# Cross-attention and a routed mixture-of-experts feed-forward layer in one kernel

A Trainium2 kernel in raw Bass, and a series of changes to it. Each change is traced through the code, then its result is given.

The kernel normalizes 1024 tokens (two batches of four 128-row tiles), attends them to a short context, adds the residual, and sends each token through one chosen expert of a mixture-of-experts layer. Each engine runs its own instruction stream inside one block. The Tensor engine does transposes and matmuls into eight PSUM banks, the Scalar and Vector engines normalize, take the softmax and copy banks out to SBUF, and the GPSIMD engine makes constants, inverse roots, and the indirect gathers and scatters. Tokens are ranked per expert with 0/1 matmuls, gathered into up to fifteen tiles of 128 rows, put through two expert layers, and scattered to the output. All order between engines comes from explicit semaphores, and the optional expert tiles sit under runtime `If` blocks.

## The inputs

The reference program's inputs, by name, type and shape:

~~~text
x: float32 [2, 512, 128]
ctx_1024: float32 [2, 77, 128]
L0_xattn_Wq: float32 [128, 128]
L0_xattn_bq: float32 [128]
L0_xattn_Wk: float32 [128, 128]
L0_xattn_bk: float32 [128]
L0_xattn_Wv: float32 [128, 128]
L0_xattn_bv: float32 [128]
L0_ffn_gate_w: float32 [128, 8]
L0_ffn_gate_b: float32 [8]
L0_ffn_w1: float32 [8, 128, 512]
L0_ffn_b1: float32 [8, 512]
L0_ffn_w2: float32 [8, 512, 128]
L0_ffn_b2: float32 [8, 128]
~~~

## The kernel

This version passes the check below.

~~~python
from contextlib import ExitStack
import concourse.bass as bass
from concourse import mybir
F32 = mybir.dt.float32
BF16 = mybir.dt.bfloat16
F16 = mybir.dt.float16
U32 = mybir.dt.uint32
I32 = mybir.dt.int32
ALU = mybir.AluOpType
ACT = mybir.ActivationFunctionType
AX_X = mybir.AxisListType.X
P = 128
EPS = 1e-5
LOG_TINY = -87.33654
BIG = 4096.0
def xattn_moe_kernel(nc, x, ctx_in, Wq, bq, Wk, bk, Wv, bv, gate_w, gate_b, w1, b1, w2, b2, out):
    B, SQ, D = x.shape
    SKV = ctx_in.shape[1]
    E, _, H = w1.shape
    N = B * SQ
    I = SQ // P
    T = B * I
    S = E - 1
    J = S + T
    C = H // P
    SCALE = 1.0 / float(D) ** 0.5
    EXT = D + E
    ROW = EXT + 2
    RING = 4
    NB2 = E * D // P
    assert D == P and H == C * P and SKV <= P and B == 2 and E == 8 and T == S + 1
    rows_dram = nc.dram_tensor("token_rows", [N, ROW], F32).ap()
    b2_dram = nc.dram_tensor("b2_parts", [3, E * D], BF16).ap()
    with ExitStack() as ctx:
        def sb(name, shape, dt=F32):
            return ctx.enter_context(nc.sbuf_tensor(name, shape, dt))
        def sem(name):
            return ctx.enter_context(nc.semaphore(name))
        bank = [ctx.enter_context(nc.psum_tensor(f"bank{i}", [P, 512], F32)) for i in range(8)]
        x_sb = sb("x_sb", [P, B, I, EXT])
        ctx_sb = sb("ctx_sb", [SKV, B, D])
        wq_sb, wk_sb, wv_sb = sb("wq_sb", [P, D]), sb("wk_sb", [P, D]), sb("wv_sb", [P, D])
        bq_sb, bk_sb, bv_sb = sb("bq_sb", [P, 1]), sb("bk_sb", [P, 1]), sb("bv_sb", [1, D])
        bv_col = sb("bv_col", [P, 1])
        gw_sb, gb_sb = sb("gw_sb", [P, E]), sb("gb_sb", [P, E])
        w1_sb = sb("w1_sb", [P, S, H])
        w2_sb = sb("w2_sb", [P, S, C, D])
        b1_sb, b1T = sb("b1_sb", [E * C, P]), sb("b1T", [P, E, C])
        w1_more, w2_more = sb("w1_more", [P, T, H]), sb("w2_more", [P, T, C, D])
        b1_more, b2_more = sb("b1_more", [P, T, C]), sb("b2_more", [3, T, D], BF16)
        b2_sb = sb("b2_sb", [P, NB2])
        ident = sb("ident", [P, P])
        centre = sb("centre", [P, P])
        before = sb("before", [P, P], BF16)
        ones_bf = sb("ones_bf", [P, P], BF16)
        ones_row = sb("ones_row", [1, P])
        half = sb("half", [P, I])
        lo_iota = sb("lo_iota", [P, P], F16)
        e_iota = sb("e_iota", [P, E])
        j_iota = sb("j_iota", [P, J])
        j_less_e = sb("j_less_e", [1, T, E])
        thr = sb("thr", [P, T])
        skip0 = sb("skip0", [1, T + 1, E], BF16)
        token = sb("token", [P, T])
        minus_e = sb("minus_e", [P, E + 1])
        warm = sb("warm", [1, 1])
        ctxT, wqT = sb("ctxT", [P, B, SKV]), sb("wqT", [P, P])
        kT = sb("kT", [P, B, SKV])
        score_w = sb("score_w", [P, B, SKV + E])
        bq_share = sb("bq_share", [P, 1])
        vT, v_sb = sb("vT", [P, B, SKV]), sb("v_sb", [SKV, B, EXT])
        stats, mv, varp, rstd = sb("stats", [P, T, 6]), sb("mv", [P, T, 2]), sb("varp", [P, T]), sb("rstd", [P, T])
        std = sb("std", [P, T])
        shift, mean_n = sb("shift", [P, T]), sb("mean_n", [P, T])
        xn, xT = sb("xn", [P, B, I, D]), sb("xT", [P, B, I, P])
        p_sb, pn_sb = sb("p_sb", [P, B, I, SKV]), sb("pn_sb", [P, B, I, SKV])
        smax, nsmax, ssum, sinv = (sb(n, [P, B, I]) for n in ("smax", "nsmax", "ssum", "sinv"))
        pT = sb("pT", [SKV, B, I, P])
        rows = sb("rows", [P, B, I, ROW])
        stats2, mv2, varp2, rstd2 = (sb("stats2", [P, T, 6]), sb("mv2", [P, T, 2]), sb("varp2", [P, T]),
                                     sb("rstd2", [P, T]))
        zr = sb("zr", [P, T, E])
        z, zd, ez = sb("z", [P, T, E]), sb("zd", [P, T, E]), sb("ez", [P, T, E])
        top, top_at = sb("top", [P, T, 8]), sb("top_at", [P, T, 8], U32)
        second, pick = sb("second", [P, T]), sb("pick", [P, T])
        first_best, weight, weighted = (sb(n, [P, T]) for n in ("first_best", "weight", "weighted"))
        esum, inv_esum = sb("esum", [P, T]), sb("inv_esum", [P, T])
        r3, f3 = sb("r3", [P, T, E]), sb("f3", [P, T, E])
        chosen = sb("chosen", [P, T + 1, E], BF16)
        ntile, first = sb("ntile", [P, E + 1]), sb("first", [P, E + 1])
        cmp8, cmpj = sb("cmp8", [P, E, T]), sb("cmpj", [1, T, E])
        expert_f = sb("expert_f", [1, T])
        table = sb("table", [1, T + 1], I32)
        rtok, lo, hi = sb("rtok", [P, T], I32), sb("lo", [P, T], I32), sb("hi", [P, T], I32)
        ftok, tile_of = sb("ftok", [P, T]), sb("tile_of", [P, T])
        own_tile, from_own = sb("own_tile", [P, T]), sb("from_own", [P, T])
        moved = sb("moved", [P, T])
        hit = sb("hit", [P, T, 2, J], F16)
        lo_hot = sb("lo_hot", [P, T, P], F16)
        src_row, dst_row = sb("src_row", [P, J], U32), sb("dst_row", [P, J], U32)
        emptyv = sb("emptyv", [P, J])
        part = sb("part", [P, 3, NB2], BF16)
        rest = sb("rest", [P, 2, NB2])
        b2_rows = sb("b2_rows", [3, E * D], BF16)
        gat = sb("gat", [P, J, ROW])
        xs, xsT = sb("xs", [P, 2, D]), sb("xsT", [P, 2, P])
        hT = sb("hT", [P, 2, C, P])
        y_sb = sb("y_sb", [P, J, D])
        x_loaded = [sem(f"x_loaded{b}") for b in range(B)]
        ctx_loaded, wq_loaded, wk_loaded, wv_loaded = (sem(n) for n in (
            "ctx_loaded", "wq_loaded", "wk_loaded", "wv_loaded"))
        bk_loaded, gate_loaded, experts_loaded, b1_loaded = (sem(n) for n in (
            "bk_loaded", "gate_loaded", "experts_loaded", "b1_loaded"))
        bq_loaded, gw_loaded, bv_col_loaded = sem("bq_loaded"), sem("gw_loaded"), sem("bv_col_loaded")
        b2_loaded, b2_stored, b2_ready = sem("b2_loaded"), sem("b2_stored"), sem("b2_ready")
        pool_chain, dve_chain = sem("pool_chain"), sem("dve_chain")
        ident_ready, consts_ready, centre_ready, ones_bf_ready, ones_row_ready, warm_ready = (sem(n) for n in (
            "ident_ready", "consts_ready", "centre_ready", "ones_bf_ready", "ones_row_ready", "warm_ready"))
        ctxT_ps, wqT_ps, kT_ps, sw_ps, vT_ps, v_ps, gwc_ps = (sem(n) for n in (
            "ctxT_ps", "wqT_ps", "kT_ps", "sw_ps", "vT_ps", "v_ps", "gwc_ps"))
        ctxT_ready, wqT_ready, kT_ready, gwc_ready, score_w_ready, vT_ready, v_ready = (sem(n) for n in (
            "ctxT_ready", "wqT_ready", "kT_ready", "gwc_ready", "score_w_ready", "vT_ready", "v_ready"))
        var_ready, rstd_ready, shift_ready = sem("var_ready"), sem("rstd_ready"), sem("shift_ready")
        act_xn_ready, dve_xn_ready, xT_ps, xT_ready = sem("act_xn_ready"), sem("dve_xn_ready"), sem("xT_ps"), sem("xT_ready")
        s_ps, max_ready, p_ready, pT_ps, pT_ready = (sem(n) for n in (
            "s_ps", "max_ready", "p_ready", "pT_ps", "pT_ready"))
        pn_ready, x1_ps, stats_ready = sem("pn_ready"), sem("x1_ps"), sem("stats_ready")
        xg_ready, x1_ready, zd_ready, ez_ready = (sem(n) for n in ("xg_ready", "x1_ready", "zd_ready", "ez_ready"))
        pick_ready, weight_ready, esum_ready = sem("pick_ready"), sem("weight_ready"), sem("esum_ready")
        lo_ready, pool_hot_ready, means_ready = sem("lo_ready"), sem("pool_hot_ready"), sem("means_ready")
        chosen_ready, rank_ps, hot_ready, slot_ps = (sem(n) for n in (
            "chosen_ready", "rank_ps", "hot_ready", "slot_ps"))
        parts_ready, rows_ready, rows_stored = sem("parts_ready"), sem("rows_ready"), sem("rows_stored")
        src_ready, dst_ready, table_ready = sem("src_ready"), sem("dst_ready"), sem("table_ready")
        gathered = [sem(f"gathered{k}") for k in range(RING)]
        more_loaded = [sem(f"more_loaded{k}") for k in range(T)]
        late_stored = [sem(f"late_stored{j}") for j in range(T, J)]
        xs_ready, xsT_ps, xsT_ready, y_ps, y_ready, y_stored = (sem(n) for n in (
            "xs_ready", "xsT_ps", "xsT_ready", "y_ps", "y_ready", "y_stored"))
        act_h_ps, act_h_ready, dve_h_ps, dve_h_ready = (sem(n) for n in (
            "act_h_ps", "act_h_ready", "dve_h_ps", "dve_h_ready"))
        x_dram = x.rearrange("b (p i) d -> b p i d", i=I)
        rows_store = rows_dram.rearrange("(b p i) c -> b p i c", b=B, i=I)
        out_dram = out.rearrange("b s d -> (b s) d")
        s_bank, pT_bank, xT_bank = [bank[0], bank[1]], [bank[2], bank[3]], [bank[6], bank[7]]
        def s_tile(b, i, n=SKV + E):
            return s_bank[b][:, i * (SKV + E):i * (SKV + E) + n]
        def x1_tile(b, i):
            return bank[4 + 2 * b + i // 2][:, (i % 2) * EXT:(i % 2 + 1) * EXT]
        def w1_of(j, c):
            return (w1_sb[:, j] if j < S else w1_more[:, j - S])[:, c * P:(c + 1) * P]
        def w2_of(j, c):
            return w2_sb[:, j, c, :] if j < S else w2_more[:, j - S, c, :]
        def b1_of(j, c):
            return b1T[:, j + 1, c:c + 1] if j < S else b1_more[:, j - S, c:c + 1]
        def b2_of(j):
            return b2_rows[:, (j + 1) * D:(j + 2) * D] if j < S else b2_more[:, j - S, :]
        xsT_bank = [bank[6], bank[0]]
        act_h_bank, dve_h_bank = [bank[4], bank[2]], [bank[5], bank[3]]
        y_bank = [bank[7], bank[1]]
        HALF = C // 2
        POOL_HOT = 3
        WARM = [24, 9, 0, 2, 6, 6, 0, 60, 36, 40, 4]
        def is_a_tile(eng, tiles, j):
            return eng.If(tiles > j)
        block = ctx.enter_context(nc.Block())
        @block.sync
        def _(sp):
            sp.dma_start(x_sb[:, 0, :, 0:D], x_dram[0]).then_inc(x_loaded[0], 16)
            sp.dma_start(ctx_sb[:, :, :], ctx_in.rearrange("b s d -> s b d")).then_inc(ctx_loaded, 16)
            sp.dma_start(wq_sb[:, :], Wq).then_inc(wq_loaded, 16)
            sp.dma_start(x_sb[:, 1, :, 0:D], x_dram[1]).then_inc(x_loaded[1], 16)
            sp.dma_start(bq_sb[:, :], bq.rearrange("(d a) -> d a", a=1)).then_inc(bq_loaded, 16)
            sp.dma_start(wv_sb[:, :], Wv).then_inc(wv_loaded, 16)
            sp.dma_start(bv_col[:, :], bv.rearrange("(d a) -> d a", a=1)).then_inc(bv_col_loaded, 16)
            sp.dma_start(bv_sb[:, :], bv.rearrange("(a d) -> a d", a=1)).then_inc(wv_loaded, 16)
            sp.dma_start(gb_sb[:, :], gate_b.rearrange("(a e) -> a e", a=1).to_broadcast([P, E])).then_inc(gate_loaded, 16)
            sp.dma_start(b2_sb[:, :], b2.rearrange("e d -> (e d)").rearrange("(p f) -> p f", p=P)).then_inc(b2_loaded, 16)
            sp.dma_start(b1_sb[:, :], b1.rearrange("e (c q) -> (e c) q", q=P)).then_inc(b1_loaded, 16)
            for lo_e, hi_e in ((1, E // 2), (E // 2, E)):
                sp.dma_start(w1_sb[:, lo_e - 1:hi_e - 1], w1[lo_e:hi_e].rearrange("e d h -> d e h")).then_inc(experts_loaded, 16)
                for e in range(lo_e, hi_e):
                    sp.dma_start(w2_sb[:, e - 1], w2[e].rearrange("(c p) d -> p c d", p=P)).then_inc(experts_loaded, 16)
            sp.wait_ge(parts_ready, 1)
            sp.dma_start(b2_dram.rearrange("j (p f) -> p j f", p=P), part[:, :, :]).then_inc(b2_stored, 16)
            sp.wait_ge(b2_stored, 16)
            sp.dma_start(b2_rows[:, :], b2_dram).then_inc(b2_ready, 16)
            for b in range(B):
                sp.wait_ge(x1_ready, 2 * (b + 1))
                sp.dma_start(rows_store[b][:, :, 0:EXT], rows[:, b, :, 0:EXT]).then_inc(rows_stored, 16)
            sp.wait_ge(means_ready, B)
            sp.wait_ge(rows_ready, 1)
            for b in range(B):
                sp.dma_start(rows_store[b][:, :, EXT:], rows[:, b, :, EXT:]).then_inc(rows_stored, 16)
            sp.wait_ge(table_ready, 1)
            tiles = sp.value_load(table[0:1, T:T + 1], min_val=T, max_val=J)
            def fetch_weights(k):
                e = sp.value_load(table[0:1, k:k + 1], min_val=0, max_val=E - 1)
                here = more_loaded[k]
                sp.dma_start(w1_more[:, k, :], w1[bass.ds(e, 1)].rearrange("e d h -> d (e h)")).then_inc(here, 16)
                sp.dma_start(w2_more[:, k], w2[bass.ds(e, 1)].rearrange("e (c p) d -> p (e c) d", p=P)).then_inc(here, 16)
                sp.dma_start(b1_more[:, k, :], b1T[:, bass.ds(e, 1), :].rearrange("p e c -> p (e c)")).then_inc(here, 16)
                sp.dma_start(b2_more[:, k, :], b2_dram.rearrange("j (e d) -> j e d", e=E)[:, bass.ds(e, 1)]
                             .rearrange("j e d -> j (e d)")).then_inc(here, 16)
            sp.wait_ge(gathered[1], 16)
            fetch_weights(0)
            with ExitStack() as more:
                for j in range(T, J):
                    more.enter_context(sp.If(tiles > j))
                    fetch_weights(j - S)
            sp.wait_ge(y_stored, 16 * T)
            with ExitStack() as more:
                for j in range(T, J):
                    more.enter_context(sp.If(tiles > j))
                    sp.wait_ge(late_stored[j - T], 16)
        @block.gpsimd
        def _(pool):
            made = [0]
            def step(ins):
                made[0] += 1
                ins.then_inc(pool_chain, 1)
            step(pool.memset(ident[:, :], 0.0))
            pool.memset(ones_bf[:, :], 1.0).then_inc(ones_bf_ready, 1)
            pool.wait_ge(pool_chain, 1)
            pool.affine_select(out=ident[:, :], in_=ident[:, :], compare_op=ALU.not_equal, fill=1.0, base=0,
                               pattern=[[-1, P]], channel_multiplier=1).then_inc(ident_ready, 1)
            step(pool.memset(centre[:, :], -1.0 / D))
            pool.wait_ge(pool_chain, made[0])
            pool.affine_select(out=centre[:, :], in_=centre[:, :], compare_op=ALU.not_equal, fill=1.0 - 1.0 / D, base=0,
                               pattern=[[-1, P]], channel_multiplier=1).then_inc(centre_ready, 1)
            pool.memset(ones_row[:, :], 1.0).then_inc(ones_row_ready, 1)
            step(pool.memset(before[:, :], 1.0))
            step(pool.memset(half[:, :], -0.5))
            step(pool.memset(skip0[:, :, 1:], 0.0))
            step(pool.memset(skip0[:, :, 0:1], float(P)))
            pool.wait_ge(pool_chain, made[0])
            def inverse_root(src, dst, b, at):
                pool.wait_ge(var_ready, at)
                t = slice(b * I, (b + 1) * I)
                pool.tensor_tensor(dst[:, t], src[:, t], half[:, :], ALU.pow).then_inc(rstd_ready, 1)
            for b in range(B):
                inverse_root(varp, rstd, b, b + 1)
            pool.affine_select(out=before[:, :], in_=before[:, :], compare_op=ALU.is_gt, fill=0.0, base=0,
                               pattern=[[1, P]], channel_multiplier=-1)
            pool.memset(minus_e[:, :], -1.0)
            pool.memset(ntile[:, 0:1], 0.0)
            pool.memset(chosen[:, T, :], 0.0)
            for tensor, pattern, base, scale in ((lo_iota, [[1, P]], 0, 0), (e_iota, [[1, E]], 0, 0), (j_iota, [[1, J]], 0, 0),
                                                 (j_less_e, [[1, T], [-1, E]], S - 1, 0), (thr, [[P, T]], P, 0),
                                                 (token, [[SQ, B], [1, I]], 0, I)):
                at = tensor[:, :, :] if tensor is j_less_e else tensor[:, :]
                last = pool.iota(at, pattern=pattern, base=base, channel_multiplier=scale,
                                 allow_small_or_imprecise_dtypes=True)
            last.then_inc(consts_ready, 1)
            pool.wait_ge(b2_loaded, 16)
            step(pool.tensor_copy(part[:, 0], b2_sb[:, :]))
            pool.wait_ge(pool_chain, made[0])
            step(pool.tensor_tensor(rest[:, 0], b2_sb[:, :], part[:, 0], ALU.subtract))
            pool.wait_ge(pool_chain, made[0])
            step(pool.tensor_copy(part[:, 1], rest[:, 0]))
            pool.wait_ge(pool_chain, made[0])
            step(pool.tensor_tensor(rest[:, 1], rest[:, 0], part[:, 1], ALU.subtract))
            pool.wait_ge(pool_chain, made[0])
            pool.tensor_copy(part[:, 2], rest[:, 1]).then_inc(parts_ready, 1)
            for b in range(B):
                inverse_root(varp2, rstd2, b, B + b + 1)
            pool.wait_ge(weight_ready, 1)
            step(pool.tensor_tensor(weighted[:, :], weight[:, :], rstd2[:, :], ALU.mult))
            pool.wait_ge(pool_chain, made[0])
            pool.wait_ge(esum_ready, 1)
            pool.tensor_tensor(rows[:, :, :, EXT + 1], weighted[:, :].rearrange("p (b i) -> p b i", b=B),
                               inv_esum[:, :].rearrange("p (b i) -> p b i", b=B), ALU.mult).then_inc(rows_ready, 1)
            pool.wait_ge(lo_ready, 1)
            for t in range(T - POOL_HOT, T):
                ins = pool.tensor_scalar(lo_hot[:, t, :], lo_iota[:, :], lo[:, t:t + 1], None, ALU.is_equal)
            ins.then_inc(pool_hot_ready, 1)
            def gather(j):
                pool.indirect_dma_start(gat[:, j, :], None, rows_dram,
                                        bass.IndirectOffsetOnAxis(src_row[:, j:j + 1], 0)).then_inc(gathered[j % RING], 16)
            def scatter(j):
                pool.wait_ge(y_ready, j + 1)
                pool.indirect_dma_start(out_dram, bass.IndirectOffsetOnAxis(dst_row[:, j:j + 1], 0), y_sb[:, j, :], None,
                                        bounds_check=N - 1, oob_is_err=False).then_inc(
                                            y_stored if j < T else late_stored[j - T], 16)
            pool.wait_ge(rows_stored, 32 * B)
            pool.wait_ge(src_ready, 1)
            for j in range(RING):
                gather(j)
            pool.wait_ge(table_ready, 1)
            tiles = pool.value_load(table[0:1, T:T + 1], min_val=T, max_val=J)
            pool.wait_ge(dst_ready, 1)
            def gather_ahead(j):
                pool.wait_ge(gathered[j % RING], 16 * (j // RING))
                gather(j)
            for j in range(J):
                ahead = j + RING
                if ahead < T:
                    gather_ahead(ahead)
                elif ahead < J:
                    with pool.If(tiles > ahead):
                        gather_ahead(ahead)
                if j < T:
                    scatter(j)
                else:
                    with pool.If(tiles > j):
                        scatter(j)
        @block.scalar
        def _(act):
            act.wait_ge(warm_ready, 1)
            act.activation(warm[:, :], warm[:, :], ACT.Exp)
            act.dma_start(wk_sb[:, :], Wk).then_inc(wk_loaded, 16)
            act.dma_start(bk_sb[:, :], bk.rearrange("(d a) -> d a", a=1)).then_inc(bk_loaded, 16)
            act.dma_start(gw_sb[:, :], gate_w).then_inc(gw_loaded, 16)
            act.wait_ge(ctxT_ps, 1)
            act.copy(ctxT[:, :, :], bank[0][:, 0:B * SKV].rearrange("p (b s) -> p b s", b=B)).then_inc(ctxT_ready, 1)
            act.wait_ge(kT_ps, 1)
            act.wait_ge(bk_loaded, 16)
            act.activation(kT[:, :, :], bank[2][:, 0:B * SKV].rearrange("p (b s) -> p b s", b=B), ACT.Identity,
                           bias=bk_sb[:, 0:1]).then_inc(kT_ready, 1)
            def normalize(b):
                act.wait_ge(x_loaded[b], 16)
                act.wait_ge(shift_ready, b + 1)
                for i in range(I // 2):
                    t = b * I + i
                    act.activation(xn[:, b, i], x_sb[:, b, i, 0:D], ACT.Identity, bias=shift[:, t:t + 1],
                                   scale=rstd[:, t:t + 1]).then_inc(act_xn_ready, 1)
            normalize(0)
            act.wait_ge(xT_ps, 1)
            act.copy(xT[:, 0], xT_bank[0][:, :].rearrange("p (i q) -> p i q", i=I)).then_inc(xT_ready, 1)
            act.wait_ge(sw_ps, 1)
            act.copy(score_w[:, :, 0:SKV], bank[3][:, 0:B * SKV].rearrange("p (b s) -> p b s", b=B)).then_inc(
                score_w_ready, 1)
            act.wait_ge(vT_ps, 1)
            act.wait_ge(bv_col_loaded, 16)
            act.activation(vT[:, :, :], bank[2][:, 0:B * SKV].rearrange("p (b s) -> p b s", b=B), ACT.Identity,
                           bias=bv_col[:, 0:1]).then_inc(vT_ready, 1)
            normalize(1)
            def exp_scores(b):
                act.wait_ge(max_ready, b + 1)
                for i in range(I):
                    act.activation(p_sb[:, b, i], s_tile(b, i, SKV), ACT.Exp, bias=nsmax[:, b, i:i + 1], scale=SCALE,
                                   accum_out=ssum[:, b, i:i + 1]).then_inc(p_ready, 1)
            exp_scores(0)
            act.wait_ge(v_ps, 1)
            act.copy(v_sb[:, :, :], bank[3][0:SKV, 0:B * EXT].rearrange("p (b d) -> p b d", b=B))
            act.copy(b1T[:, :, :], bank[3][:, B * EXT:B * EXT + E * C].rearrange("p (e c) -> p e c", c=C)).then_inc(v_ready, 1)
            exp_scores(1)
            act.wait_ge(pT_ps, 2)
            act.wait_ge(pT_ready, 1)
            act.copy(pT[:, 1], pT_bank[1][0:SKV, :].rearrange("p (i q) -> p i q", i=I)).then_inc(pT_ready, 1)
            for k in range(2 * B):
                act.wait_ge(stats_ready, k + 1)
                act.copy(rows[:, k // 2, k % 2 * 2:k % 2 * 2 + 2, 0:EXT],
                         bank[4 + k][:, 0:2 * EXT].rearrange("p (i d) -> p i d", i=2)).then_inc(x1_ready, 1)
            act.wait_ge(zd_ready, 1)
            act.activation(ez[:, :, :], zd[:, :, :], ACT.Exp).then_inc(ez_ready, 1)
            def copy_xsT(j):
                act.wait_ge(xsT_ps, j + 1)
                act.copy(xsT[:, j % 2], xsT_bank[j % 2][:, 0:P]).then_inc(xsT_ready, 1)
            def relu_half(j):
                if j >= S:
                    act.wait_ge(more_loaded[j - S], 64)
                act.wait_ge(act_h_ps, j + 1)
                for c in range(HALF):
                    act.activation(hT[:, j % 2, c], act_h_bank[j % 2][:, c * P:(c + 1) * P], ACT.Relu,
                                   bias=b1_of(j, c)).then_inc(act_h_ready, 1)
            act.wait_ge(table_ready, 1)
            tiles = act.value_load(table[0:1, T:T + 1], min_val=T, max_val=J)
            def step_and_next(j):
                if j + 1 < T:
                    copy_xsT(j + 1)
                    relu_half(j)
                elif j + 1 < J:
                    with act.If(tiles > j + 1):
                        copy_xsT(j + 1)
                        relu_half(j)
                        step_and_next(j + 1)
                    with act.Else():
                        relu_half(j)
                else:
                    relu_half(j)
            copy_xsT(0)
            for j in range(T):
                step_and_next(j)
        @block.vector
        def _(dve):
            made = [0]
            def step(ins):
                made[0] += 1
                ins.then_inc(dve_chain, 1)
                return made[0]
            def settled(at=None):
                dve.wait_ge(dve_chain, made[0] if at is None else at)
            def over_e(a, n=E):
                return a.unsqueeze(2).to_broadcast([a.shape[0], a.shape[1], n])
            def over_t(a, n=T):
                return a.unsqueeze(1).to_broadcast([a.shape[0], n, a.shape[1]])
            def variance(src, b, stats, mv, varp):
                for i in range(I):
                    last = step(dve.bn_stats(stats[:, b * I + i, :], src(i)))
                for i in range(I):
                    settled(last - I + 1 + i)
                    step(dve.bn_aggr(mv[:, b * I + i, :], stats[:, b * I + i, :]))
                settled()
                t = slice(b * I, (b + 1) * I)
                dve.tensor_scalar(varp[:, t], mv[:, t, 1], EPS, None, ALU.add).then_inc(var_ready, 1)
            def row_shift(b):
                ts = slice(b * I, (b + 1) * I)
                dve.wait_ge(rstd_ready, b + 1)
                step(dve.tensor_tensor(mean_n[:, ts], mv[:, ts, 0], rstd[:, ts], ALU.mult))
                settled()
                dve.tensor_scalar(shift[:, ts], mean_n[:, ts], -1.0, 1.0, ALU.mult, ALU.add).then_inc(shift_ready, 1)
            def normalize(t):
                dve.tensor_scalar(xn[:, t // I, t % I], x_sb[:, t // I, t % I, 0:D], rstd[:, t:t + 1], shift[:, t:t + 1],
                                  ALU.mult, ALU.add).then_inc(dve_xn_ready, 1)
            dve.memset(warm[:, :], 0.0).then_inc(warm_ready, 1)
            dve.wait_ge(x_loaded[0], 16)
            variance(lambda i: x_sb[:, 0, i, 0:D], 0, stats, mv, varp)
            row_shift(0)
            dve.wait_ge(shift_ready, 1)
            for t in range(I // 2, I):
                normalize(t)
            dve.wait_ge(bq_loaded, 16)
            step(dve.tensor_scalar(bq_share[:, :], bq_sb[:, :], 1.0 / D, None, ALU.mult))
            settled()
            dve.wait_ge(wqT_ps, 1)
            dve.tensor_scalar(wqT[:, :], bank[1][:, 0:P], bq_share[:, 0:1], None, ALU.add).then_inc(wqT_ready, 1)
            dve.wait_ge(gwc_ps, 1)
            dve.tensor_copy(score_w[:, :, SKV:], over_t(bank[4][:, 0:E], B)).then_inc(gwc_ready, 1)
            dve.wait_ge(x_loaded[1], 16)
            variance(lambda i: x_sb[:, 1, i, 0:D], 1, stats, mv, varp)
            row_shift(1)
            dve.wait_ge(shift_ready, 2)
            for t in range(I + I // 2, T):
                normalize(t)
            step(dve.tensor_tensor(std[:, :], varp[:, :], rstd[:, :], ALU.mult))
            def row_max(b):
                dve.wait_ge(s_ps, b + 1)
                step(dve.tensor_reduce(smax[:, b], s_bank[b][:, 0:I * (SKV + E)].rearrange(
                    "p (i s) -> p i s", i=I)[:, :, 0:SKV], AX_X, ALU.max))
                settled()
                dve.tensor_scalar(nsmax[:, b], smax[:, b], -SCALE, None, ALU.mult).then_inc(max_ready, 1)
            def softmax(b):
                dve.wait_ge(p_ready, I * (b + 1))
                step(dve.reciprocal(sinv[:, b], ssum[:, b]))
                dve.tensor_tensor(x_sb[:, b, :, D:], s_bank[b][:, 0:I * (SKV + E)].rearrange(
                    "p (i s) -> p i s", i=I)[:, :, SKV:], over_e(std[:, b * I:(b + 1) * I]), ALU.mult).then_inc(xg_ready, 1)
                settled()
                dve.tensor_tensor(pn_sb[:, b], p_sb[:, b], over_e(sinv[:, b], SKV), ALU.mult).then_inc(pn_ready, 1)
            row_max(0)
            dve.wait_ge(xT_ps, 2)
            dve.wait_ge(xT_ready, 1)
            dve.tensor_copy(xT[:, 1], xT_bank[1][:, :].rearrange("p (i q) -> p i q", i=I)).then_inc(xT_ready, 1)
            softmax(0)
            row_max(1)
            dve.wait_ge(pT_ps, 1)
            dve.tensor_copy(pT[:, 0], pT_bank[0][0:SKV, :].rearrange("p (i q) -> p i q", i=I)).then_inc(pT_ready, 1)
            softmax(1)
            for b in range(B):
                for i in range(I):
                    if i % 2 == 0:
                        dve.wait_ge(x1_ps, 2 * b + i // 2 + 1)
                    ins = dve.bn_stats(stats2[:, b * I + i, :], x1_tile(b, i)[:, 0:D])
                    if i % 2 == 1:
                        ins.then_inc(stats_ready, 1)
                for i in range(I):
                    t = b * I + i
                    if i % 2 == 0:
                        dve.wait_ge(stats_ready, 2 * b + i // 2 + 1)
                    step(dve.bn_aggr(mv2[:, t, :], stats2[:, t, :]))
                settled()
                ts = slice(b * I, (b + 1) * I)
                dve.tensor_scalar(varp2[:, ts], mv2[:, ts, 1], EPS, None, ALU.add).then_inc(var_ready, 1)
                dve.tensor_copy(rows[:, b, :, EXT], mv2[:, ts, 0]).then_inc(means_ready, 1)
            dve.wait_ge(gate_loaded, 16)
            dve.wait_ge(consts_ready, 1)
            for b in range(B):
                dve.wait_ge(x1_ready, 2 * (b + 1))
                dve.wait_ge(rstd_ready, B + b + 1)
                ts = slice(b * I, (b + 1) * I)
                step(dve.tensor_tensor(zr[:, ts, :], rows[:, b, :, D:EXT], over_e(rstd2[:, ts], E), ALU.mult))
                settled()
                step(dve.tensor_tensor(z[:, ts, :], zr[:, ts, :], over_t(gb_sb[:, :], I), ALU.add))
                settled()
                for i in range(I):
                    step(dve.max(top[:, b * I + i, :], z[:, b * I + i, :]))
                settled()
                for i in range(I):
                    t = b * I + i
                    step(dve.max_index(top_at[:, t, :], top[:, t, :], z[:, t, :]))
            dve.tensor_tensor(zd[:, :, :], top[:, :, :], over_e(top[:, :, 0], 8), ALU.subtract).then_inc(zd_ready, 1)
            dve.wait_ge(zd_ready, 1)
            step(dve.scalar_tensor_tensor(out=second[:, :], in0=zd[:, :, 1], scalar=LOG_TINY, in1=top_at[:, :, 1],
                                          op0=ALU.is_gt, op1=ALU.mult))
            settled()
            dve.tensor_tensor(pick[:, :], second[:, :], top_at[:, :, 0], ALU.max).then_inc(pick_ready, 1)
            dve.wait_ge(pick_ready, 1)
            dve.tensor_tensor(chosen[:, 0:T, :], over_t(e_iota[:, :]), over_e(pick[:, :]),
                              ALU.is_equal).then_inc(chosen_ready, 1)
            step(dve.tensor_scalar(own_tile[:, :], pick[:, :], -1.0, None, ALU.add))
            first_at = step(dve.tensor_tensor(first_best[:, :], second[:, :], top_at[:, :, 0], ALU.is_le))
            dve.wait_ge(ez_ready, 1)
            esum_at = step(dve.tensor_reduce(esum[:, :], ez[:, :, :], AX_X, ALU.add))
            settled(first_at)
            dve.tensor_tensor(weight[:, :], first_best[:, :], ez[:, :, 1], ALU.max).then_inc(weight_ready, 1)
            settled(esum_at)
            dve.reciprocal(inv_esum[:, :], esum[:, :]).then_inc(esum_ready, 1)
            rank = bank[2][:, 0:(T + 1) * E].rearrange("p (t e) -> p t e", e=E)
            dve.wait_ge(rank_ps, 1)
            step(dve.tensor_tensor(cmp8[:, :, :], over_e(rank[:, T, :], T), over_t(thr[:, :], E), ALU.is_gt))
            step(dve.tensor_tensor(r3[:, :, :], rank[:, 0:T, :], chosen[:, 0:T, :], ALU.mult))
            settled(made[0] - 1)
            step(dve.tensor_reduce(ntile[:, 1:], cmp8[:, :, :], AX_X, ALU.add))
            settled(made[0] - 1)
            with nc.allow_low_precision("ranks are whole numbers below 2**24"):
                step(dve.tensor_reduce(rtok[:, :], r3[:, :, :], AX_X, ALU.add))
            settled(made[0] - 1)
            step(dve.tensor_tensor_scan(first[:, :], minus_e[:, :], ntile[:, :], float(E), ALU.add, ALU.add))
            settled(made[0] - 1)
            dve.tensor_single_scalar(lo[:, :], rtok[:, :], P - 1, ALU.bitwise_and).then_inc(lo_ready, 1)
            hi_at = step(dve.tensor_single_scalar(hi[:, :], rtok[:, :], P.bit_length() - 1, ALU.arith_shift_right))
            settled(made[0] - 1)
            f3_at = step(dve.tensor_tensor(f3[:, :, :], chosen[:, 0:T, :], over_t(first[:, 0:E]), ALU.mult))
            settled(hi_at)
            dve.wait_ge(lo_ready, 1)
            for t in range(T - POOL_HOT):
                if t == 1:
                    step(dve.tensor_tensor(from_own[:, :], own_tile[:, :], hi[:, :], ALU.add))
                if t == 2:
                    settled(f3_at)
                    ftok_at = step(dve.tensor_reduce(ftok[:, :], f3[:, :, :], AX_X, ALU.add))
                if t == 3:
                    settled(ftok_at)
                    moved_at = step(dve.scalar_tensor_tensor(out=moved[:, :], in0=hi[:, :], scalar=0.0, in1=ftok[:, :],
                                                             op0=ALU.is_gt, op1=ALU.mult))
                if t == 4:
                    settled(moved_at)
                    tile_at = step(dve.tensor_tensor(tile_of[:, :], from_own[:, :], moved[:, :], ALU.add))
                step(dve.tensor_scalar(lo_hot[:, t, :], lo_iota[:, :], lo[:, t:t + 1], None, ALU.is_equal))
            settled(tile_at)
            step(dve.tensor_tensor(hit[:, :, 1, :], over_e(tile_of[:, :], J), over_t(j_iota[:, :]), ALU.is_equal))
            settled()
            dve.tensor_tensor(hit[:, :, 0, :], hit[:, :, 1, :], over_e(token[:, :], J), ALU.mult).then_inc(hot_ready, 1)
            step(dve.tensor_tensor(cmpj[:, :, :], over_t(first[0:1, 1:]), j_less_e[:, :, :], ALU.is_le))
            settled()
            step(dve.tensor_reduce(expert_f[:, :], cmpj[:, :, :], AX_X, ALU.add))
            step(dve.tensor_scalar(table[:, T:T + 1], first[0:1, E:E + 1], float(E), None, ALU.add))
            settled(made[0] - 1)
            dve.tensor_scalar(table[:, 0:T], expert_f[:, :], float(E - 1), None, ALU.min).then_inc(table_ready, 1)
            dve.wait_ge(slot_ps, 1)
            dve.tensor_copy(src_row[:, :], bank[3][:, 0:J]).then_inc(src_ready, 1)
            step(dve.tensor_scalar(emptyv[:, :], bank[3][:, J:2 * J], -BIG, BIG, ALU.mult, ALU.add))
            settled()
            dve.tensor_tensor(dst_row[:, :], emptyv[:, :], bank[3][:, 0:J], ALU.add).then_inc(dst_ready, 1)
            def scale_rows(j):
                dve.wait_ge(gathered[j % RING], 16 * (j // RING + 1))
                dve.tensor_scalar(xs[:, j % 2], gat[:, j, 0:D], gat[:, j, EXT:EXT + 1], gat[:, j, EXT + 1:EXT + 2], ALU.subtract,
                                  ALU.mult).then_inc(xs_ready, 1)
            def relu_half(j):
                if j >= S:
                    dve.wait_ge(more_loaded[j - S], 64)
                dve.wait_ge(dve_h_ps, j + 1)
                for c in range(HALF, C):
                    dve.tensor_scalar(hT[:, j % 2, c], dve_h_bank[j % 2][:, (c - HALF) * P:(c - HALF + 1) * P],
                                      b1_of(j, c), 0.0, ALU.add, ALU.max).then_inc(dve_h_ready, 1)
            def add_residual(j):
                dve.wait_ge(y_ps, j + 1)
                dve.tensor_tensor(y_sb[:, j, :], y_bank[j % 2][:, 0:D], gat[:, j, 0:D], ALU.add).then_inc(y_ready, 1)
            def step_and_next(j):
                if j + 1 < T:
                    scale_rows(j + 1)
                    relu_half(j)
                    if j:
                        add_residual(j - 1)
                elif j + 1 < J:
                    with dve.If(tiles > j + 1):
                        scale_rows(j + 1)
                        relu_half(j)
                        add_residual(j - 1)
                        step_and_next(j + 1)
                    with dve.Else():
                        finish(j)
                else:
                    finish(j)
            def finish(j):
                relu_half(j)
                add_residual(j - 1)
                add_residual(j)
            dve.wait_ge(table_ready, 1)
            tiles = dve.value_load(table[0:1, T:T + 1], min_val=T, max_val=J)
            scale_rows(0)
            for j in range(T):
                step_and_next(j)
        @block.tensor
        def _(pe):
            def keep_warm(n, to):
                for _ in range(n):
                    pe.matmul(to[:, 0:P], ones_bf[:, :], ones_bf[:, :], start=True, stop=True)
            pe.wait_ge(ones_bf_ready, 1)
            keep_warm(WARM[0], bank[7])
            pe.wait_ge(ident_ready, 1)
            pe.wait_ge(ctx_loaded, 16)
            for b in range(B):
                ins = pe.transpose(bank[0][:, b * SKV:(b + 1) * SKV], ctx_sb[:, b, :], ident[0:SKV, 0:SKV])
            ins.then_inc(ctxT_ps, 1)
            keep_warm(WARM[1], bank[7])
            pe.wait_ge(wk_loaded, 16)
            pe.wait_ge(ctxT_ready, 1)
            ctxT_all = ctxT[:, :, :].rearrange("p b s -> p (b s)")
            pe.matmul(bank[2][:, 0:B * SKV], wk_sb[:, :], ctxT_all, start=True, stop=True).then_inc(kT_ps, 1)
            pe.wait_ge(centre_ready, 1)
            pe.wait_ge(wq_loaded, 16)
            pe.matmul(bank[1][:, 0:P], wq_sb[:, :], centre[:, :], start=True, stop=True).then_inc(wqT_ps, 1)
            pe.wait_ge(gw_loaded, 16)
            pe.matmul(bank[4][:, 0:E], centre[:, :], gw_sb[:, :], start=True, stop=True).then_inc(gwc_ps, 1)
            def transpose_x(b):
                for i in range(I):
                    if i < I // 2:
                        pe.wait_ge(act_xn_ready, b * (I // 2) + i + 1)
                    else:
                        pe.wait_ge(dve_xn_ready, b * (I - I // 2) + i - I // 2 + 1)
                    ins = pe.transpose(xT_bank[b][:, i * P:(i + 1) * P], xn[:, b, i], ident[:, :])
                ins.then_inc(xT_ps, 1)
            keep_warm(WARM[10], bank[7])
            transpose_x(0)
            pe.wait_ge(kT_ready, 1)
            pe.wait_ge(wqT_ready, 1)
            pe.matmul(bank[3][:, 0:B * SKV], wqT[:, :], kT[:, :, :].rearrange("p b s -> p (b s)"),
                      start=True, stop=True).then_inc(sw_ps, 1)
            def scores(b):
                pe.wait_ge(xT_ready, b + 1)
                for i in range(I):
                    ins = pe.matmul(s_tile(b, i), xT[:, b, i], score_w[:, b], start=True, stop=True)
                ins.then_inc(s_ps, 1)
            pe.wait_ge(wv_loaded, 32)
            pe.matmul(bank[2][:, 0:B * SKV], wv_sb[:, :], ctxT_all, start=True, stop=True).then_inc(vT_ps, 1)
            pe.wait_ge(gwc_ready, 1)
            pe.wait_ge(score_w_ready, 1)
            keep_warm(WARM[3], bank[7])
            scores(0)
            transpose_x(1)
            pe.wait_ge(ones_row_ready, 1)
            for b in range(B):
                o = bank[3][0:SKV, b * EXT:b * EXT + D]
                pe.matmul(o, ctxT[:, b, :], wv_sb[:, :], start=True, stop=False)
                pe.matmul(o, ones_row[:, 0:SKV], bv_sb[:, :], start=False, stop=True)
            pe.wait_ge(b1_loaded, 16)
            pe.transpose(bank[3][:, B * EXT:B * EXT + E * C], b1_sb[:, :], ident[0:E * C, 0:E * C])
            pe.wait_ge(vT_ready, 1)
            for b in range(B):
                ins = pe.matmul(bank[3][0:SKV, b * EXT + D:(b + 1) * EXT], vT[:, b, :], score_w[:, b, SKV:],
                                start=True, stop=True)
            ins.then_inc(v_ps, 1)
            scores(1)
            def transpose_p(b):
                pe.wait_ge(pn_ready, b + 1)
                for i in range(I):
                    ins = pe.transpose(pT_bank[b][0:SKV, i * P:(i + 1) * P], pn_sb[:, b, i], ident[:, :])
                ins.then_inc(pT_ps, 1)
            def add_x(b):
                pe.wait_ge(xg_ready, b + 1)
                for i in range(I):
                    pe.matmul(x1_tile(b, i), ident[:, :], x_sb[:, b, i, :], start=i % 2 == 0, stop=False,
                              skip_group_check=True)
            def attend(b):
                pe.wait_ge(pT_ready, b + 1)
                for i in range(I):
                    ins = pe.matmul(x1_tile(b, i), pT[:, b, i], v_sb[:, b], start=False, stop=True, skip_group_check=True)
                    if i % 2 == 1:
                        ins.then_inc(x1_ps, 1)
            keep_warm(WARM[4], xT_bank[0])
            transpose_p(0)
            add_x(0)
            pe.wait_ge(v_ready, 1)
            attend(0)
            keep_warm(WARM[5], bank[6])
            transpose_p(1)
            add_x(1)
            attend(1)
            keep_warm(WARM[7], bank[2])
            pe.wait_ge(consts_ready, 1)
            pe.wait_ge(chosen_ready, 1)
            rank = bank[2][:, 0:(T + 1) * E]
            pe.matmul(rank, ones_bf[0:1, :], skip0[:, :, :].rearrange("a t e -> a (t e)"), start=True, stop=False,
                      skip_group_check=True)
            for t in range(T):
                pe.matmul(rank[:, (t + 1) * E:], ones_bf[:, :],
                          chosen[:, t, :].unsqueeze(1).to_broadcast([P, T - t, E]),
                          start=False, stop=False, skip_group_check=True)
            pe.matmul(rank, before[:, :], chosen[:, :, :].rearrange("p t e -> p (t e)"), start=False, stop=True,
                      skip_group_check=True).then_inc(rank_ps, 1)
            keep_warm(WARM[8], bank[0])
            pe.wait_ge(hot_ready, 1)
            pe.wait_ge(pool_hot_ready, 1)
            for t in range(T):
                ins = pe.matmul(bank[3][:, 0:2 * J], lo_hot[:, t, :], hit[:, t].rearrange("p a j -> p (a j)"),
                                start=t == 0, stop=t == T - 1)
            ins.then_inc(slot_ps, 1)
            def turn_x(j):
                pe.wait_ge(xs_ready, j + 1)
                pe.transpose(xsT_bank[j % 2][:, 0:P], xs[:, j % 2], ident[:, :]).then_inc(xsT_ps, 1)
            def layer1(j):
                if j >= S:
                    pe.wait_ge(more_loaded[j - S], 64)
                pe.wait_ge(xsT_ready, j + 1)
                for c in range(C):
                    to, at, done = ((act_h_bank, c, act_h_ps) if c < HALF else (dve_h_bank, c - HALF, dve_h_ps))
                    ins = pe.matmul(to[j % 2][:, at * P:(at + 1) * P], w1_of(j, c), xsT[:, j % 2], start=True, stop=True)
                    if c in (HALF - 1, C - 1):
                        ins.then_inc(done, 1)
            def layer2(j):
                if j >= 2:
                    pe.wait_ge(y_ready, j - 1)
                for c in range(C):
                    if c < HALF:
                        pe.wait_ge(act_h_ready, HALF * j + c + 1)
                    else:
                        pe.wait_ge(dve_h_ready, (C - HALF) * j + c - HALF + 1)
                    pe.matmul(y_bank[j % 2][:, 0:D], hT[:, j % 2, c], w2_of(j, c), start=c == 0, stop=False)
                pe.matmul(y_bank[j % 2][:, 0:D], ones_bf[0:3, :], b2_of(j), start=False, stop=True).then_inc(y_ps, 1)
            def step_and_next(j):
                layer1(j)
                if j + 1 < T:
                    turn_x(j + 1)
                    if j:
                        layer2(j - 1)
                elif j + 1 < J:
                    with pe.If(tiles > j + 1):
                        turn_x(j + 1)
                        layer2(j - 1)
                        step_and_next(j + 1)
                    with pe.Else():
                        layer2(j - 1)
                        layer2(j)
                else:
                    layer2(j - 1)
                    layer2(j)
            pe.wait_ge(b2_ready, 16)
            pe.wait_ge(experts_loaded, 16 * (2 + S))
            pe.wait_ge(table_ready, 1)
            tiles = pe.value_load(table[0:1, T:T + 1], min_val=T, max_val=J)
            keep_warm(WARM[9], bank[0])
            turn_x(0)
            for j in range(T):
                step_and_next(j)
_INS = ['x', 'ctx_1024', 'L0_xattn_Wq', 'L0_xattn_bq', 'L0_xattn_Wk', 'L0_xattn_bk', 'L0_xattn_Wv', 'L0_xattn_bv',
        'L0_ffn_gate_w', 'L0_ffn_gate_b', 'L0_ffn_w1', 'L0_ffn_b1', 'L0_ffn_w2', 'L0_ffn_b2']
def kernel(**inputs):
    import numpy as _np
    import concourse.bacc as _bacc
    from concourse import mybir as _mybir
    from concourse.bass_utils import run_bass_kernel_spmd as _run
    nc = _bacc.Bacc("TRN2", target_bir_lowering=False, num_devices=1)
    arrays, args = {}, []
    for name in _INS:
        a = _np.ascontiguousarray(inputs[name])
        arrays[f"in_{name}"] = a
        args.append(nc.dram_tensor(f"in_{name}", a.shape, _mybir.dt.from_np(a.dtype), kind="ExternalInput").ap())
    shape = inputs['x'].shape
    args.append(nc.dram_tensor("out_0", shape, _mybir.dt.float32, kind="ExternalOutput").ap())
    xattn_moe_kernel(nc, *args)
    r = _run(nc, [arrays], core_ids=[0])
    return r.results[0]["out_0"]
~~~

## The check

Each version is built for the chip and then run in the instruction-level simulator with its race detector on. The run must end, and the outputs must be finite and agree with the reference within bounds. A version can fail by a data race (a PSUM bank conflict among them), a semaphore race, a deadlock, NaN or inf, wrong values, a read of memory that it has not written, or a refusal by the build. The simulator fills memory that was never written with NaN and refuses most reads of bytes that still belong to an earlier tile.

## Change 1, to the kernel above

~~~diff
--- before.py
+++ after.py
@@ -317,14 +317,11 @@
             act.wait_ge(bk_loaded, 16)
             act.activation(kT[:, :, :], bank[2][:, 0:B * SKV].rearrange("p (b s) -> p b s", b=B), ACT.Identity,
                            bias=bk_sb[:, 0:1]).then_inc(kT_ready, 1)
-            def normalize(b):
-                act.wait_ge(x_loaded[b], 16)
-                act.wait_ge(shift_ready, b + 1)
-                for i in range(I // 2):
-                    t = b * I + i
-                    act.activation(xn[:, b, i], x_sb[:, b, i, 0:D], ACT.Identity, bias=shift[:, t:t + 1],
-                                   scale=rstd[:, t:t + 1]).then_inc(act_xn_ready, 1)
-            normalize(0)
+            act.wait_ge(x_loaded[0], 16)
+            act.wait_ge(shift_ready, 1)
+            for i in range(I // 2):
+                act.activation(xn[:, 0, i], x_sb[:, 0, i, 0:D], ACT.Identity, bias=shift[:, i:i + 1],
+                               scale=rstd[:, i:i + 1]).then_inc(act_xn_ready, 1)
             act.wait_ge(xT_ps, 1)
             act.copy(xT[:, 0], xT_bank[0][:, :].rearrange("p (i q) -> p i q", i=I)).then_inc(xT_ready, 1)
             act.wait_ge(sw_ps, 1)
@@ -334,17 +331,11 @@
             act.wait_ge(bv_col_loaded, 16)
             act.activation(vT[:, :, :], bank[2][:, 0:B * SKV].rearrange("p (b s) -> p b s", b=B), ACT.Identity,
                            bias=bv_col[:, 0:1]).then_inc(vT_ready, 1)
-            normalize(1)
-            def exp_scores(b):
+            for b in range(B):
                 act.wait_ge(max_ready, b + 1)
                 for i in range(I):
                     act.activation(p_sb[:, b, i], s_tile(b, i, SKV), ACT.Exp, bias=nsmax[:, b, i:i + 1], scale=SCALE,
                                    accum_out=ssum[:, b, i:i + 1]).then_inc(p_ready, 1)
-            exp_scores(0)
-            act.wait_ge(v_ps, 1)
-            act.copy(v_sb[:, :, :], bank[3][0:SKV, 0:B * EXT].rearrange("p (b d) -> p b d", b=B))
-            act.copy(b1T[:, :, :], bank[3][:, B * EXT:B * EXT + E * C].rearrange("p (e c) -> p e c", c=C)).then_inc(v_ready, 1)
-            exp_scores(1)
             act.wait_ge(pT_ps, 2)
             act.wait_ge(pT_ready, 1)
             act.copy(pT[:, 1], pT_bank[1][0:SKV, :].rearrange("p (i q) -> p i q", i=I)).then_inc(pT_ready, 1)
@@ -431,8 +422,6 @@
             variance(lambda i: x_sb[:, 1, i, 0:D], 1, stats, mv, varp)
             row_shift(1)
             dve.wait_ge(shift_ready, 2)
-            for t in range(I + I // 2, T):
-                normalize(t)
             step(dve.tensor_tensor(std[:, :], varp[:, :], rstd[:, :], ALU.mult))
             def row_max(b):
                 dve.wait_ge(s_ps, b + 1)
@@ -448,9 +437,14 @@
                 settled()
                 dve.tensor_tensor(pn_sb[:, b], p_sb[:, b], over_e(sinv[:, b], SKV), ALU.mult).then_inc(pn_ready, 1)
             row_max(0)
+            for t in range(I, T):
+                normalize(t)
             dve.wait_ge(xT_ps, 2)
             dve.wait_ge(xT_ready, 1)
             dve.tensor_copy(xT[:, 1], xT_bank[1][:, :].rearrange("p (i q) -> p i q", i=I)).then_inc(xT_ready, 1)
+            dve.wait_ge(v_ps, 1)
+            dve.tensor_copy(v_sb[:, :, :], bank[3][0:SKV, 0:B * EXT].rearrange("p (b d) -> p b d", b=B))
+            dve.tensor_copy(b1T[:, :, :], bank[3][:, B * EXT:B * EXT + E * C].rearrange("p (e c) -> p e c", c=C)).then_inc(v_ready, 1)
             softmax(0)
             row_max(1)
             dve.wait_ge(pT_ps, 1)
@@ -615,10 +609,11 @@
             pe.matmul(bank[4][:, 0:E], centre[:, :], gw_sb[:, :], start=True, stop=True).then_inc(gwc_ps, 1)
             def transpose_x(b):
                 for i in range(I):
-                    if i < I // 2:
-                        pe.wait_ge(act_xn_ready, b * (I // 2) + i + 1)
+                    t = b * I + i
+                    if t < I // 2:
+                        pe.wait_ge(act_xn_ready, t + 1)
                     else:
-                        pe.wait_ge(dve_xn_ready, b * (I - I // 2) + i - I // 2 + 1)
+                        pe.wait_ge(dve_xn_ready, t - I // 2 + 1)
                     ins = pe.transpose(xT_bank[b][:, i * P:(i + 1) * P], xn[:, b, i], ident[:, :])
                 ins.then_inc(xT_ps, 1)
             keep_warm(WARM[10], bank[7])
@@ -660,8 +655,7 @@
             def add_x(b):
                 pe.wait_ge(xg_ready, b + 1)
                 for i in range(I):
-                    pe.matmul(x1_tile(b, i), ident[:, :], x_sb[:, b, i, :], start=i % 2 == 0, stop=False,
-                              skip_group_check=True)
+                    pe.matmul(x1_tile(b, i), ident[:, :], x_sb[:, b, i, :], start=True, stop=False, skip_group_check=True)
             def attend(b):
                 pe.wait_ge(pT_ready, b + 1)
                 for i in range(I):
~~~

The change normalizes all of batch 1 on the Vector engine after `row_max(0)`, moves the `v_sb` and `b1T` copies there, and gives every `add_x` matmul `start=True`. Two things are to be checked: whether the Vector engine's wait on `v_ps` before `softmax(0)` can always be met, and whether each `x1_tile` still holds its `add_x` term as an accumulable value when `attend` adds to it.

The Vector engine reaches its wait on `v_ps` after `row_max(0)`, four `normalize` calls and the copy into `xT[:, 1]`. On the Tensor engine the increment of `v_ps` stands behind `scores(0)`, `transpose_x(1)`, `ones_row_ready`, `b1_loaded` and `vT_ready`. `transpose_x(1)` needs `dve_xn_ready` 3 to 6, and all six increments precede the wait. The Scalar engine raises `vT_ready` ahead of its `Exp` loop. The wait needs nothing issued after it, so it is met.

`x1_tile` puts tiles 0 and 1 in columns 0:136 and 136:272 of one bank, and tiles 2 and 3 in the next. `add_x` issues all four matmuls before `attend` issues any. The Trainium skill's page "PSUM — Partial Sum Buffer" says that a starting matmul clears the written-bits of its whole bank, and that a non-starting one overwrites where the bit is clear. So i = 1 with `start=True` clears tile 0's bits, and i = 3 clears tile 2's.

`attend` uses `start=False`: tiles 1 and 3 add, tiles 0 and 2 are overwritten. Half the rows of each batch lose their `x_sb` term, and the output is wrong.

Verdict: it gives wrong values.

Result: the version gave wrong values.

~~~text
output 0 (2, 512, 128): relative error 6.871e-01 (under 2e-2 is asked for); farthest at (1, 476, 117): 0.9522484540939331 for -3.7211596965789795
~~~

## Change 2, to the kernel above

~~~diff
--- before.py
+++ after.py
@@ -317,14 +317,11 @@
             act.wait_ge(bk_loaded, 16)
             act.activation(kT[:, :, :], bank[2][:, 0:B * SKV].rearrange("p (b s) -> p b s", b=B), ACT.Identity,
                            bias=bk_sb[:, 0:1]).then_inc(kT_ready, 1)
-            def normalize(b):
-                act.wait_ge(x_loaded[b], 16)
-                act.wait_ge(shift_ready, b + 1)
-                for i in range(I // 2):
-                    t = b * I + i
-                    act.activation(xn[:, b, i], x_sb[:, b, i, 0:D], ACT.Identity, bias=shift[:, t:t + 1],
-                                   scale=rstd[:, t:t + 1]).then_inc(act_xn_ready, 1)
-            normalize(0)
+            act.wait_ge(x_loaded[0], 16)
+            act.wait_ge(shift_ready, 1)
+            for i in range(I // 2):
+                act.activation(xn[:, 0, i], x_sb[:, 0, i, 0:D], ACT.Identity, bias=shift[:, i:i + 1],
+                               scale=rstd[:, i:i + 1]).then_inc(act_xn_ready, 1)
             act.wait_ge(xT_ps, 1)
             act.copy(xT[:, 0], xT_bank[0][:, :].rearrange("p (i q) -> p i q", i=I)).then_inc(xT_ready, 1)
             act.wait_ge(sw_ps, 1)
@@ -334,17 +331,11 @@
             act.wait_ge(bv_col_loaded, 16)
             act.activation(vT[:, :, :], bank[2][:, 0:B * SKV].rearrange("p (b s) -> p b s", b=B), ACT.Identity,
                            bias=bv_col[:, 0:1]).then_inc(vT_ready, 1)
-            normalize(1)
-            def exp_scores(b):
+            for b in range(B):
                 act.wait_ge(max_ready, b + 1)
                 for i in range(I):
                     act.activation(p_sb[:, b, i], s_tile(b, i, SKV), ACT.Exp, bias=nsmax[:, b, i:i + 1], scale=SCALE,
                                    accum_out=ssum[:, b, i:i + 1]).then_inc(p_ready, 1)
-            exp_scores(0)
-            act.wait_ge(v_ps, 1)
-            act.copy(v_sb[:, :, :], bank[3][0:SKV, 0:B * EXT].rearrange("p (b d) -> p b d", b=B))
-            act.copy(b1T[:, :, :], bank[3][:, B * EXT:B * EXT + E * C].rearrange("p (e c) -> p e c", c=C)).then_inc(v_ready, 1)
-            exp_scores(1)
             act.wait_ge(pT_ps, 2)
             act.wait_ge(pT_ready, 1)
             act.copy(pT[:, 1], pT_bank[1][0:SKV, :].rearrange("p (i q) -> p i q", i=I)).then_inc(pT_ready, 1)
@@ -431,8 +422,6 @@
             variance(lambda i: x_sb[:, 1, i, 0:D], 1, stats, mv, varp)
             row_shift(1)
             dve.wait_ge(shift_ready, 2)
-            for t in range(I + I // 2, T):
-                normalize(t)
             step(dve.tensor_tensor(std[:, :], varp[:, :], rstd[:, :], ALU.mult))
             def row_max(b):
                 dve.wait_ge(s_ps, b + 1)
@@ -448,9 +437,14 @@
                 settled()
                 dve.tensor_tensor(pn_sb[:, b], p_sb[:, b], over_e(sinv[:, b], SKV), ALU.mult).then_inc(pn_ready, 1)
             row_max(0)
+            for t in range(I, T):
+                normalize(t)
             dve.wait_ge(xT_ps, 2)
             dve.wait_ge(xT_ready, 1)
             dve.tensor_copy(xT[:, 1], xT_bank[1][:, :].rearrange("p (i q) -> p i q", i=I)).then_inc(xT_ready, 1)
+            dve.wait_ge(v_ps, 1)
+            dve.tensor_copy(v_sb[:, :, :], bank[3][0:SKV, 0:B * EXT].rearrange("p (b d) -> p b d", b=B))
+            dve.tensor_copy(b1T[:, :, :], bank[3][:, B * EXT:B * EXT + E * C].rearrange("p (e c) -> p e c", c=C)).then_inc(v_ready, 1)
             softmax(0)
             row_max(1)
             dve.wait_ge(pT_ps, 1)
@@ -615,10 +609,11 @@
             pe.matmul(bank[4][:, 0:E], centre[:, :], gw_sb[:, :], start=True, stop=True).then_inc(gwc_ps, 1)
             def transpose_x(b):
                 for i in range(I):
-                    if i < I // 2:
-                        pe.wait_ge(act_xn_ready, b * (I // 2) + i + 1)
+                    t = b * I + i
+                    if t < I // 2:
+                        pe.wait_ge(act_xn_ready, t + 1)
                     else:
-                        pe.wait_ge(dve_xn_ready, b * (I - I // 2) + i - I // 2 + 1)
+                        pe.wait_ge(dve_xn_ready, t - I // 2 + 1)
                     ins = pe.transpose(xT_bank[b][:, i * P:(i + 1) * P], xn[:, b, i], ident[:, :])
                 ins.then_inc(xT_ps, 1)
             keep_warm(WARM[10], bank[7])
~~~

The change moves the Scalar engine's half of batch 1's normalization, and the copies into `v_sb` and `b1T`, to the Vector engine, and renumbers the waits in `transpose_x`. Two things are to be checked: whether each wait in `transpose_x` matches the engine and count that mark its `xn` tile written, and whether the Vector engine's wait on `v_ps` depends on nothing that it issues later.

The Scalar engine writes `xn[:, 0, 0]` and `xn[:, 0, 1]`, raising `act_xn_ready` to 1 and 2. The Vector engine writes t = 2 and 3, and after `row_max(0)` t = 4 to 7, raising `dve_xn_ready` to 1 through 6. `transpose_x` waits for `act_xn_ready` 1 and 2 at t = 0 and 1, and for `dve_xn_ready` t - 1, that is 1 to 6, at t = 2 to 7. Each wait names its tile's writer and count. `row_max(0)` needs only `scores(0)`, issued before `transpose_x(1)`.

Before `v_ps` the Tensor engine needs those six increments, `ones_row_ready`, `b1_loaded` and `vT_ready`, which the Scalar engine raises before its `Exp` loop. None comes from behind the Vector engine's wait.

The second copy raises `v_ready`; the Trainium skill's page "PSUM — Partial Sum Buffer" calls this engine's queue strict FIFO. `transpose_p(1)` rewrites `bank[3]` only behind `pe.wait_ge(v_ready, 1)`. The Scalar and Vector engines and the SP queue read `b1T` behind `table_ready`, which the Vector engine raises later. Every reader finds its data.

Verdict: it passes the check.

Result: the version passed the check.

## Change 3, on top of change 2

~~~diff
--- before.py
+++ after.py
@@ -660,17 +660,19 @@
             def attend(b):
                 pe.wait_ge(pT_ready, b + 1)
                 for i in range(I):
-                    ins = pe.matmul(x1_tile(b, i), pT[:, b, i], v_sb[:, b], start=False, stop=True, skip_group_check=True)
+                    pe.matmul(x1_tile(b, i), ident[:, :], x_sb[:, b, i, :], start=True, stop=False)
+                    ins = pe.matmul(x1_tile(b, i), pT[:, b, i], v_sb[:, b], start=False, stop=True)
                     if i % 2 == 1:
                         ins.then_inc(x1_ps, 1)
             keep_warm(WARM[4], xT_bank[0])
             transpose_p(0)
-            add_x(0)
             pe.wait_ge(v_ready, 1)
+            pe.wait_ge(xg_ready, 1)
+            keep_warm(WARM[5], xT_bank[0])
             attend(0)
-            keep_warm(WARM[5], bank[6])
             transpose_p(1)
-            add_x(1)
+            pe.wait_ge(xg_ready, 2)
+            keep_warm(WARM[6], bank[2])
             attend(1)
             keep_warm(WARM[7], bank[2])
             pe.wait_ge(consts_ready, 1)
~~~

The change moves the `x_sb` identity matmul into `attend`, directly before each tile's `pT` matmul, drops the `add_x` calls, and rearranges the `xg_ready` waits and `keep_warm` calls. Two things are to be checked: whether each `start=True` in `attend` leaves the other tile of its bank with its full sum, and whether each `keep_warm` target holds no value still to be read.

In `attend` each tile gets two adjacent matmuls: `ident` with `x_sb` at `start=True`, then `pT` with `v_sb` at `start=False`. Tiles 0 and 1 share a bank in columns 0:136 and 136:272; tiles 2 and 3 share the next. The Trainium skill's page "PSUM — Partial Sum Buffer" says that a start clears the bank's written-bits but not its data, and that matmuls complete in program order. When i = 1 starts, tile 0 already holds both terms and nothing adds to it again, so the cleared bits cost it nothing. Tile 1 then writes and adds its own terms. `x1_ps` rises at i = 1 and 3, after both tiles of a bank.

`WARM[4]` and `WARM[5]` are 6 each, into `xT_bank[0]`, which is `bank[6]`. The wait on `xT_ready` in `scores(0)` shows that bank copied out, and its next values come in `attend(1)`, by a start. `WARM[6]` is 0 and issues nothing.

`softmax(b)` issues `xg_ready` before `pn_ready`, so the moved waits hold up nothing new, and both precede their reads of `x_sb`.

Verdict: it passes the check.

Result: the version passed the check.

## Change 4, to the kernel above

~~~diff
--- before.py
+++ after.py
@@ -615,10 +615,11 @@
             pe.matmul(bank[4][:, 0:E], centre[:, :], gw_sb[:, :], start=True, stop=True).then_inc(gwc_ps, 1)
             def transpose_x(b):
                 for i in range(I):
-                    if i < I // 2:
-                        pe.wait_ge(act_xn_ready, b * (I // 2) + i + 1)
+                    t = b * I + i
+                    if t < I // 2:
+                        pe.wait_ge(act_xn_ready, t + 1)
                     else:
-                        pe.wait_ge(dve_xn_ready, b * (I - I // 2) + i - I // 2 + 1)
+                        pe.wait_ge(dve_xn_ready, t - I // 2 + 1)
                     ins = pe.transpose(xT_bank[b][:, i * P:(i + 1) * P], xn[:, b, i], ident[:, :])
                 ins.then_inc(xT_ps, 1)
             keep_warm(WARM[10], bank[7])
~~~

The change renumbers the waits in `transpose_x` over both batches, so that only the first `I // 2` tiles wait on `act_xn_ready` and all others on `dve_xn_ready`. Two things are to be checked: whether each batch 1 tile of `xn` is waited for on the semaphore of the engine that writes it, and whether `dve_xn_ready` reaches every count for which `transpose_x` waits.

In batch 1 the Scalar engine's `normalize(1)` writes `xn[:, 1, 0]` and `xn[:, 1, 1]`, raising `act_xn_ready` to 3 and 4. The Vector engine's loop `for t in range(I + I // 2, T)` writes t = 6 and 7, raising `dve_xn_ready` to 3 and 4. At t = 4 `transpose_x(1)` now waits for `dve_xn_ready` 3, which marks `xn[:, 1, 2]`, and reads `xn[:, 1, 0]`.

What the Tensor engine has already awaited from the Scalar engine is `act_xn_ready` 2, `xT_ready` 1, `score_w_ready` 1 and earlier counts, all raised ahead of `normalize(1)`. `shift_ready` 2 releases the Scalar and Vector engines alike and sets no order between them. The read of `xn[:, 1, 0]` is therefore unordered against its write: a data race, and a chip could transpose a tile not yet written.

`dve_xn_ready` gets four increments in all, at t = 2, 3, 6 and 7, while the waits at t = 6 and 7 ask for 5 and 6. That would hang too, but it stands two tiles later on the Tensor stream, so the race at t = 4 is met first.

Verdict: it fails with a data race.

Result: the version failed with a data race.

~~~text
RaceCondition: Single-core race (core 0)
READ(xn) without proper synchronization with prior op WRITE(xn) which is Activation instruction #12, but this READ is only synchronized with Activation instructions through #10.
Prior Instruction I-639 : ACT Activation wait:S[shift_ready]>=2 out=[dt.float32@xn_set+512:[[1024, 128], [1, 128]]] in=[dt.float32@x_sb_set+544:[[1088, 128], [1, 128]], dt.float32@shift_set+4:[[8, 128], [1, 1]], dt.float32@rstd_set+4:[[8, 128], [1, 1]], 0] func=ActivationFunctionType.Identity  update:S[act_xn_ready]++1
[cut]
~~~
